# A change to a kernel

A Trainium2 kernel in raw Bass. Each change is traced through the code before it is run; then its result is given, and at the end why.

## The inputs

The reference program's inputs, by name, type and shape:

~~~text
L0_attn_x: float32 [4, 512, 128]
L0_attn_W_dq: float32 [64, 128]
L0_attn_W_uq: float32 [128, 64]
L0_attn_W_dkv: float32 [64, 128]
L0_attn_W_uk: float32 [128, 64]
L0_attn_W_uv: float32 [128, 64]
L0_attn_W_o: float32 [128, 128]
L0_ffn_router_w: float32 [128, 8]
L0_ffn_w0_kernel: float32 [8, 128, 688]
L0_ffn_w1_kernel: float32 [8, 128, 688]
L0_ffn_wo_kernel: float32 [8, 688, 128]
L1_attn_Wq: float32 [128, 128]
L1_attn_Wk: float32 [128, 128]
L1_attn_Wv: float32 [128, 128]
L1_attn_Wo: float32 [128, 128]
L1_attn_bo: float32 [128]
L1_ffn_Wr1: float32 [128, 32]
L1_ffn_br1: float32 [32]
L1_ffn_Wr2: float32 [32, 8]
L1_ffn_br2: float32 [8]
L1_ffn_Ws1: float32 [128, 512]
L1_ffn_bs1: float32 [512]
L1_ffn_Ws2: float32 [512, 128]
L1_ffn_bs2: float32 [128]
L1_ffn_We1: float32 [8, 128, 512]
L1_ffn_be1: float32 [8, 512]
L1_ffn_We2: float32 [8, 512, 128]
L1_ffn_be2: float32 [8, 128]
~~~

## The kernel

This version passes the check below. Parts that the changes do not touch are left out, as marked.

~~~python
from contextlib import ExitStack
import concourse.bass as bass
from concourse import mybir
F32 = mybir.dt.float32
F32R = mybir.dt.float32r
F16 = mybir.dt.float16
U32 = mybir.dt.uint32
I32 = mybir.dt.int32
BF16 = mybir.dt.bfloat16
ALU = mybir.AluOpType
ACT = mybir.ActivationFunctionType
AX = mybir.AxisListType.X
P = 128
BATCH, SEQ, C = 4, 512, 128
TOK = BATCH * SEQ
TILES = TOK // P
QT = SEQ // P
BLOCKS = TOK // 512
EPS = 1e-5
G, E = 8, 8
GTOK = TOK // G
CAP = (int(2.0 * GTOK / E) + 3) // 4 * 4
HID0 = 688
HCH = -(-HID0 // P)
HP = 8 * -(-HID0 // (8 * HCH))
HSZ = [min(HP, HID0 - HP * c) for c in range(HCH)]
SLOTS = E * CAP
# ... lines 28 to 31 left out
TURN = [2, 4]
RING0 = 4
EP = SLOTS // P
HID1 = 512
ICH = HID1 // P
E1 = E + 1
RH = C // 4
RING = 8
POOL_HEADS = 4
TOP = 2
STATIC = E
SLOTS1 = 256
# ... lines 44 to 49 stand in the diff
FIRST_SPARE = BLOCKS + TILE_ORDER.index(STATIC)
def spare_of(w):
    v = TILE_ORDER[w - BLOCKS] if w >= BLOCKS else 0
# ... lines 53 to 55 left out
def width(w):
    return 512 if w < BLOCKS else SLOTS1
PAIRS1 = TOP * TILES
# ... lines 59 to 65 stand in the diff
QUADS = NH // 4
UNITS = BATCH * QUADS
SCALE = float(HD) ** -0.5
# ... lines 69 to 79 left out
SPLIT_ORDER = [("up", e) for e in range(EARLY)] + [("router", 0), ("up", E)] + [("up", e) for e in range(EARLY, E)] + \
              [("down", E)] + [("down", e) for e in range(E)]
FIRST_DOWN = SPLIT_ORDER.index(("down", E))
SPLITS = len(SPLIT_ORDER)
CONST_PARTS = [("ident", P), ("upper", P), ("zeros", SEQ - P), ("mask_qk", P), ("mask_kq", P), ("rev", E),
               ("q_lo", 1), ("k_lo", 1), ("k_one", 1), ("iota", CAP),
               ("cols", P), ("token", TILES), ("below", E * E), ("e_slots", E), ("spare_slots", E), ("e_id", E),
               ("spare_id", SPARE)]
CONST_AT = {}
CONST_N = 0
for _name, _n in CONST_PARTS:
    CONST_AT[_name] = (CONST_N, CONST_N + _n)
    CONST_N += _n
def constants():
    import numpy as np
    t = np.zeros((P, CONST_N), np.float32)
    def part(name):
        a, b = CONST_AT[name]
        return t[:, a:b]
    row = np.arange(P)[:, None]
    col = np.arange(P)[None, :]
    part("ident")[:] = row == col
    part("iota")[:] = 1 + np.arange(CAP)
    part("upper")[:] = row < col
    part("mask_qk")[:] = np.where(col > row, NEG, 0.0)
    part("mask_kq")[:] = np.where(row > col, NEG, 0.0)
    part("cols")[:] = np.arange(P)
    part("token")[:] = P * np.arange(TILES)[None, :] + row
    part("below")[:] = (np.arange(E)[None, :] < np.arange(E)[:, None]).reshape(-1)
    part("e_slots")[:] = SLOTS1 * np.arange(E)
    part("spare_slots")[:] = SLOTS1 * (STATIC - 1 - np.arange(E))
    part("e_id")[:] = np.arange(E)
    part("spare_id")[:] = np.arange(SPARE)
    part("rev")[:] = E - np.arange(E)
# ... lines 114 to 118 left out
class Chain:
    def __init__(self, eng, sem):
        self.eng, self.sem, self.n, self.i, self.per = eng, sem, 0, None, 0
    def step(self, ins):
        self.need(self.mark(ins))
    def mark(self, ins):
        ins.then_inc(self.sem, 1)
        self.n += 1
        return self.n
    def need(self, n):
        self.eng.wait_ge(self.sem, n if self.i is None else self.i * self.per + n)
    def loop(self, i, per):
        self.i, self.per, self.start = i, per, self.n
# ... lines 132 to 135 left out
def program(nc, a, const, out):
    ctx = ExitStack()
    with ctx:
        where = {}
        def sb(name, shape, dt=F32):
            where[name] = -(-nc.sbuf_base // 32) * 32
            return ctx.enter_context(nc.sbuf_tensor(name, shape, dt))
        def over(name, under, skip, shape, dt):
            return nc.alloc_sbuf_tensor_at(name, shape, dt, offset=where[under] + skip)
        def sem(name):
            return ctx.enter_context(nc.semaphore(name))
        def sems(phase, names):
            return {n: sem(f"{phase}_{n}") for n in names.split()}
        K = sb("consts", [P, CONST_N])
        def const_part(name, rows=P):
            lo, hi = CONST_AT[name]
# ... lines 152 to 161 left out
        X = sb("X", [P, TILES, C])
        normed = sb("normed", [P, 2 * TOK])
        XN = normed[:, 0:TOK].rearrange("p (t c) -> p t c", t=TILES)
# ... lines 165 to 175 left out
        lg, ex, raw, eq, key, m1, rest, m2, place = [te("r_" + n) for n in
# ... lines 177 to 180 left out
        w1t, w2t, e2t, dent = [tt("t_" + n) for n in "w1 w2 e2 den".split()]
# ... lines 182 to 184 left out
        at = [(2 * HID0 + HCH * C) * n for n in range(2)]
        w_f = [warena[:, o:o + 2 * HID0].rearrange("p (k h) -> p k h", k=2) for o in at]
        wo_s = [warena[:, o + 2 * HID0:o + 2 * HID0 + HCH * C].rearrange("p (c m) -> p c m", c=HCH) for o in at]
        wide = sb("wide", [P, TILES, SLOTS])
        wide_r = over("wide_r", "wide", 0, [P, TILES, SLOTS], F32R)
        cmb = sb("cmb", [P, 4, SLOTS])
# ... lines 191 to 195 left out
        ei = sb("ei", [P, E, G, CAP])
        eo = sb("eo", [P, G, E, CAP])
# ... lines 198 to 218 left out
        h1 = eo_f[0:RH + 1, 0:TOK]
        wide_f = wide[:, :, :].rearrange("p t s -> p (t s)")
        def wide_part(k, n):
            return wide_f[:, 1024 * k:1024 * k + n]
        hid_h = over("hid_high", "wide", 0, [P, RING, 512], F32R)
        hid_f = over("hid_full", "wide", 4 * RING * 512, [P, RING, 512], F32)
# ... lines 225 to 239 stand in the diff
        spare_dl = [over(f"spare_dl{n}", u, o + 6144, [P, ICH, C], F32R) for n, (u, o) in enumerate(spare_at)]
        m_b = sb("m_b", [P, TILES + 1, E], BF16)
# ... lines 242 to 255 stand in the diff
                              ("uqT", KVL, C), ("woT0", C, C), ("mqT", C, C), ("keffT", KVL, C), ("veff", KVL, C),
                              ("be1_rows", E1 * ICH, P), ("be2_rows", E1, C)):
            awk[n] = eo_f[0:rows, at:at + cols]
# ... lines 259 to 271 left out
        nm = sb("nm", [4, 2, SEQ], F32R)
# ... lines 273 to 279 left out
        o_T = over("o_T", "nm", 0, [P, 4 * P], F32)
        o_rows = ei_f[:, TOK:2 * TOK].rearrange("p (t c) -> p t c", t=TILES)
        kvT_t = eo_f[:, 0:4 * 2 * C].rearrange("p (s k d h) -> p s k d h", s=4, k=2, d=HD)
# ... lines 283 to 288 stand in the diff
        otmp = sb("otmp", [P, 16, HD])
        prepared = [(uqT, KVL, C), (woT0, C, C), (wq_rep[:, :, 0:3, :], C, C), (mqT, C, C), (keffT, KVL, C), (veff, KVL, C),
                    (wk_rep[:, :, 0:3, :], C, C), (wv[:, :], C, C)] + \
# ... lines 292 to 295 left out
        B = [pairs[n // 2][:, n % 2, :] for n in range(8)]
# ... lines 297 to 302 left out
        table = B[4][:, (2 * TILES + 1) * E:(2 * TILES + 1) * E + TABLE]
        slot = experts_of(B[4], (2 * TILES + 1) * E + TABLE, TILES)
        gates_p, key_p = [experts_of(B[5], n * TILES * E, TILES) for n in range(2)]
# ... lines 306 to 327 stand in the diff
              sems("f1", F1), sems("at1", MX)]
        PH.append(dict(PH[3]))
        for half, s in enumerate(PH):
            s["half"] = half
# ... lines 332 to 345 stand in the diff
            return n + s["pass1"] * PER1[name]
        def projected(n):
            return 2 + n if isinstance(n, int) and n < 6 else 6
# ... lines 349 to 362 left out
        def nm_dmas(eng, s, units):
            for u, j in units:
                eng.wait_ge(s["nm"], u + 1)
# ... lines 366 to 369 left out
        def _(sp):
            sp.dma_start(IDENT, const[:, 0:P]).then_inc(ident_in, 16)
            xv = a["L0_attn_x"].rearrange("b (t p) c -> p (b t) c", p=P)
            for q in range(4):
                sp.dma_start(X[:, 4 * q:4 * q + 4, :], xv[:, 4 * q:4 * q + 4, :]).then_inc(x_in, 16)
# ... lines 375 to 399 left out
            def experts(s):
# ... lines 401 to 403 left out
                with sp.Fori(0, E // 2 - 1) as i:
                    for n in range(2):
                        sp.wait_ge(s["up"], HCH * (2 * i + n + 1))
                        load_up(n, 2 * i + n + 2)
                        sp.wait_ge(s["down"], 2 * i + n + 1)
# ... lines 409 to 414 left out
            def mixing(s):
                with sp.Fori(0, BATCH) as i:
# ... lines 417 to 420 left out
                          .then_inc(s["o_out"], 16)
                    sp.wait_ge(s["o_out"], 64 * i + 64)
                    rows = heads_d[bass.ds(i, 1), :, :, :].rearrange("b h s d -> (b h s d)")
# ... lines 424 to 433 stand in the diff
                    for dst, src in ((spare_uh, u1h), (spare_ul, u1l)):
                        sp.dma_start(dst[r][:, :].bitcast(F32), src[:, bass.ds(e, 1), :].rearrange("p e h -> p (e h)").bitcast(F32))\
                          .then_inc(s[f"sw{r}"], 16)
                    for dst, src in ((spare_dh, d1h), (spare_dl, d1l)):
# ... lines 438 to 467 stand in the diff
            sp.wait_ge(PH[2]["up"], HCH * E)
            for e in range(E):
                sp.dma_start(d1[:, e, :, :], a[f1 + "We2"][e].rearrange("(c p) o -> p c o", p=P)).then_inc(d1_in, 16)
# ... lines 471 to 474 left out
            for q in range(4):
                sp.wait_ge(PH[5]["x"], n1(PH[5], "x", q + 1))
                sp.dma_start(out.rearrange("b (t p) c -> p (b t) c", p=P)[:, 4 * q:4 * q + 4, :],
                             X[:, 4 * q:4 * q + 4, :]).then_inc(x_out, 16)
            sp.wait_ge(x_out, 64)
        @block.gpsimd
        def _(pool):
# ... lines 482 to 486 left out
            pool.memset(m_b[:, TILES, :], 0.0).then_inc(zeros_up, 1)
            def token_low(s):
                for q in range(BLOCKS):
                    pool.wait_ge(mx0["xh"], BLOCKS * s["pass"] + q + 1)
                    pool.wait_ge(ln["xt_ps"], BLOCKS * s["half"] + q + 1)
                    part = slice(4 * q, 4 * q + 4)
# ... lines 493 to 498 left out
            def low_parts(s):
# ... lines 500 to 515 left out
                def gate(t, half):
                    rows = wide_r[:, bass.ds(t, 2), :].bitcast(F32).rearrange("p t (e c) -> p t e c", e=E)
# ... lines 518 to 559 left out
                def step(u, j, first=False, last=False):
                    if not last:
                        products(u + 1, (j + 1) % 4)
                    if not first:
                        weigh(u - 1, (j + 3) % 4)
# ... lines 565 to 576 left out
            def bias_row(s):
                pool.memset(h1[RH:RH + 1, :], 1.0).then_inc(s["ones_row"], 1)
            def split_weights():
                for n in range(EARLY, SPLITS):
                    full, hi, lo = expert_weights(n)
                    pool.wait_ge(split_h, n + 1)
                    if n == EARLY + 6:
# ... lines 584 to 586 left out
                        pool.wait_ge(PH[3]["ones_row"], 1)
                    if n >= EARLY + 4:
                        pool.wait_ge(ln["xn"], TILES * PH[3]["half"] + (4 if n < EARLY + 6 else TILES))
                    pool.tensor_tensor(lo, full, hi.bitcast(F32), ALU.subtract).then_inc(split_l, 1)
                pool.wait_ge(split_l, SPLITS)
            def mixture1(s):
                for k in range(POOL_UNITS * ICH):
# ... lines 594 to 619 stand in the diff
            values(PH[1])
            token_low(PH[2])
            first_low(PH[2])
# ... lines 623 to 628 left out
        def _(act):
            roots = 0
            def norm_std(t0, t1):
                nonlocal roots
                roots += 1
                act.wait_ge(ln["var"], roots)
                act.activation(std[:, t0:t1], std[:, t0:t1], ACT.Sqrt).then_inc(ln["std"], 1)
            def norm_block(s, q):
                act.wait_ge(ln["xt_ps"], BLOCKS * s["half"] + q + 1)
                dst = XT if s["split"] is None else XTH
                act.activation(dst[:, 512 * q:512 * q + 512], B[q % 2], ACT.Copy).then_inc(ln["xt"], 1)
# ... lines 640 to 642 left out
            def rectify(s, q):
                act.wait_ge(s["h1_ps"], n1(s, "h1_ps", q + 1))
                act.activation(h1[0:RH, 512 * q:512 * q + 512], B[2 + q % 2][0:RH, :], ACT.Relu,
                               bias=br1c[:, 0:1]).then_inc(s["h1"], 1)
            def high_weights(first, last):
                for n in range(first, last):
                    full, hi, _ = expert_weights(n)
# ... lines 650 to 652 left out
            def take(k):
                dst, rows, cols = prepared[k]
# ... lines 655 to 659 left out
            def mixture0(s, first):
# ... lines 661 to 682 left out
                act.sem_inc(s["eo"], 2)
# ... lines 684 to 687 left out
                def high(c, i, n, first, last):
                    if c < 2:
                        rows, cc = ((HP, slice(0, HCH - 1)), (HSZ[-1], slice(HCH - 1, HCH)))[c]
# ... lines 691 to 782 left out
            def attention(s):
                norm(s)
                def hi(n, k):
# ... lines 786 to 794 left out
                def step(u, j, base, do):
                    n = base
                    for x in range(8):
                        kt, rp = x // 2, x % 2
                        q0 = P * kt
                        act.wait_ge(s["st"], 8 * u + x + 1)
                        act.activation(pt[:, kt, 2 * rp:2 * rp + 2, q0:SEQ], pairs[1 + rp][:, :, q0:SEQ],
                                       ACT.Exp, scale=SCALE).then_inc(s["exp"], 1)
                        if x in (0, 4) and "a" in do:
                            hi(n, x // 4)
                            n += 1
                        if x == 1 and "o" in do:
                            act.wait_ge(s["pv"], u)
                            act.activation(osb, B[7], ACT.Copy).then_inc(s["os"], 1)
                        if x == 2 and "m" in do:
                            max_hi(n, u + 1, (j + 1) % 4)
                            n += 1
# ... lines 812 to 829 left out
            def mixing(s):
# ... lines 831 to 843 left out
                def turned(b):
# ... lines 845 to 881 left out
        def _(dve):
# ... lines 883 to 910 left out
            def low_block(s, q):
                dve.wait_ge(ln["xt"], BLOCKS * s["half"] + q + 1)
                cols = slice(512 * q, 512 * q + 512)
# ... lines 914 to 918 left out
                dve.tensor_tensor(lg[:, :, :], lps, bc(top[:, :]), ALU.subtract).then_inc(s["shifted"], 1)
# ... lines 920 to 933 left out
            def mixture0(s, first):
# ... lines 935 to 969 left out
                with dve.Fori(0, E // 2) as i:
                    for n in range(2):
                        for c in range(HCH):
# ... lines 973 to 979 left out
                            dve.tensor_tensor(hid0_l[0:m, ring, :], hid0_f[0:m, ring, :], hid0_h[0:m, ring, :].bitcast(F32),
                                              ALU.subtract).then_inc(mx0["rest"], 1)
                            if c in TURN:
                                at = 4 * i + 2 * n + TURN.index(c)
                                dve.wait_ge(s["ct_ps"], at + 1)
# ... lines 985 to 994 left out
            def add_half(s, q, ps):
                dve.wait_ge(s["out"], q + 1)
                xq = X[:, 4 * q:4 * q + 4, :].rearrange("p t c -> p (t c)")
                ins = dve.scalar_tensor_tensor(xq, ps, 0.5, xq, ALU.mult, ALU.add)
                ins.then_inc(s["x"], 1)
                dve.wait_ge(s["x"], q + 1)
            COLS, TOKEN, E_SLOTS, SPARE_SLOTS, E_ID, SPARE_ID = [
                const_part(n) for n in "cols token e_slots spare_slots e_id spare_id".split()]
            BELOW = const_part("below").rearrange("p (e f) -> p e f", f=E)
            def places1(s):
                dve.wait_ge(s["ranked"], n1(s, "ranked", 1))
                count = ranks[:, TILES, :]
                ch.step(dve.tensor_scalar(spares[:, :], count, float(SLOTS1), None, ALU.is_gt))
# ... lines 1008 to 1016 left out
                ch.step(dve.tensor_tensor(slot, slot, bce(E_SLOTS), ALU.add))
                for m, at in ((m1, m1_p), (m2, m2_p)):
# ... lines 1019 to 1043 stand in the diff
                i = SPARE_ID.unsqueeze(2).to_broadcast([P, SPARE, E])
                dve.tensor_tensor(spare_to[:, :], spare_from[:, :], spares[:, :], ALU.add)
                ch.step(dve.tensor_tensor(spare_m[:, :, :], i, row(spare_from[:, :]), ALU.is_ge))
# ... lines 1047 to 1056 left out
                dve.tensor_reduce(be2o[:, :], spare_m[:, :, :], AX, ALU.add).then_inc(s["spare"], 1)
            def mixture1(s):
# ... lines 1059 to 1065 left out
                dve.tensor_tensor(m_b[:, 0:TILES, :], m1[:, :, :], m2[:, :, :], ALU.add).then_inc(s["m"], 1)
                places1(s)
                def low(w, c):
                    k = ICH * w + c
                    ring = k % RING
                    dve.wait_ge(s["silu"], n1(s, "silu", k + 1))
                    if c == ICH - 1:
                        dve.wait_ge(s["hi"], n1(s, "hi", w - POOL_UNITS + 1))
                    n = width(w)
                    dve.tensor_tensor(hid_l[:, ring, 0:n], hid_f[:, ring, 0:n], hid_h[:, ring, 0:n].bitcast(F32),
                                      ALU.subtract).then_inc(s["rest"], 1)
                def high(w):
                    k = ICH * w + ICH - 1
                    dve.wait_ge(s["silu"], n1(s, "silu", k + 1))
                    n = width(w)
                    dve.tensor_copy(hid_h[:, k % RING, 0:n], hid_f[:, k % RING, 0:n]).then_inc(s["hi"], 1)
# ... lines 1082 to 1084 left out
                def expert_out(w):
                    dve.wait_ge(s["down"], n1(s, "down", w + 1))
                    if w - BLOCKS >= 2:
                        dve.wait_ge(s["turned"], n1(s, "turned", w - 1))
                    if w == FIRST_SPARE:
                        dve.wait_ge(s["spare"], n1(s, "spare", 1))
                    dve.tensor_scalar(y_s[:, w % 2, :], B[6 + w % 2][:, 0:SLOTS1], bias(w), None, ALU.add).then_inc(s["ys"], 1)
                def take(w):
                    dve.wait_ge(s["turned"], n1(s, "turned", w + 1))
                    if w < BLOCKS:
                        xq = X[:, 4 * w:4 * w + 4, :].rearrange("p t c -> p (t c)")
# ... lines 1096 to 1104 stand in the diff
                def lows(w, between):
                    for c in range(ICH):
                        if c == ICH - 1:
# ... lines 1108 to 1126 left out
                dve.wait_ge(s["tanh"], n1(s, "tanh", 1))
                dve.tensor_scalar(w1t[:, :], e2t[:, :], 0.25, 0.25, ALU.mult, ALU.add)
                ch.step(dve.tensor_scalar(w2t[:, :], e2t[:, :], -0.25, 0.25, ALU.mult, ALU.add))
# ... lines 1130 to 1147 stand in the diff
                        norm_stats(4 * q, 4 * q + 4)
                if more:
                    norm_apply(TILES - 4, TILES, parts)
            def attention(s):
                def split(n, u, j, k):
                    dve.wait_ge(s["a_full"], n + 1)
                    dve.wait_ge(s["a_hi"], 2 * u + k + 1)
                    dst, lo = ((qs, Q_LO), (ks, K_LO))[k]
                    dve.scalar_tensor_tensor(dst[j], qk_hi[:, k, :].bitcast(F32), lo, B[projected(n)], ALU.mult, ALU.add)\
                       .then_inc(s["a_free"], 1)
                def max_lo(n, u, j):
                    dve.wait_ge(s["nm_hi"], u + 1)
                    dve.scalar_tensor_tensor(nm[:, 1, :], B[6][0:4, :], -1.0, nm[:, 0, :].bitcast(F32),
                                             ALU.mult, ALU.subtract).then_inc(s["nm"], 1)
                    dve.wait_ge(s["nm"], u + 1)
                    dve.sem_inc(s["a_free"], 1)
                def maxima(u, j, g):
                    r, blocks = MAXIMA[g]
                    dve.wait_ge(s["mx_ps"], NMAX * u + g + 1)
                    at = 0
                    for qt in blocks:
                        n = P * (qt + 1)
                        part = B[g % 2][:, at:at + n]
# ... lines 1171 to 1182 left out
                def heads_add(n, u, b, j):
                    dve.wait_ge(s["a_free"], n + 1)
                    o4 = otmp[:, :, :].rearrange("p (t r) d -> p t (r d)", r=4)
                    cols = slice(4 * HD * j, 4 * HD * (j + 1))
                    xs = X[:, bass.ds(4 * b, 4), cols]
                    dve.tensor_tensor(xs, xs, o4, ALU.add).then_inc(s["heads"], 1)
                def step(u, b, j, base, do):
                    n = base
                    for x in range(8):
                        if "b" in do:
                            maxima(u + 2, (j + 2) % 4, MAX_FIRST[x])
                        if x == 7 and "o" in do:
                            heads_add(n - 1, u - 1, b if j else b - 1, (j + 3) % 4)
                        if x in (1, 5) and "a" in do:
                            split(n, u + 3, (j + 3) % 4, x // 4)
                            n += 1
                        if x == 3 and "m" in do:
                            max_lo(n, u + 1, (j + 1) % 4)
                            n += 1
                        if x == 6 and "o" in do:
                            heads_out(n, u - 1)
                            n += 1
                        if "b" in do and x in MAX_SECOND:
                            maxima(u + 2, (j + 2) % 4, MAX_SECOND[x])
# ... lines 1207 to 1242 left out
                def step(u, j, score=True, exps=True, out=True):
                    last, summed = (j + 3) % 4, ch.n
                    if score:
                        dve.wait_ge(s["qkv"], u + 1)
                        if not (isinstance(u, int) and u < 2):
                            dve.wait_ge(s["sc_ps"], u - 1)
                        dve.tensor_tensor(*head_products(B[2 + j % 2][:, 0:(NH - POOL_HEADS) * HD], j, 0, NH - POOL_HEADS), ALU.mult).then_inc(s["made"], 1)
                    if exps:
                        dve.wait_ge(s["sc_ps"], u)
                        scores = B[4 + (j + 1) % 2][:, 0:NH * NH].rearrange("p (q k) -> p q k", q=NH)
                        top_of = ch.mark(dve.tensor_reduce(hmax[:, last, :], scores, AX, ALU.max))
                    if out:
                        ch.need(summed)
                        inverse = ch.mark(dve.reciprocal(hrec[:, (j + 2) % 4, :], hsum[:, (j + 2) % 4, :]))
                    if exps:
                        ch.need(top_of)
                        m3 = hmax[:, last, :].unsqueeze(2).to_broadcast([P, NH, NH])
                        dve.tensor_tensor(sc_t[:, last, :, :], scores, m3, ALU.subtract).then_inc(s["sub"], 1)
                    if out:
                        outputs(u - 2, (j + 2) % 4)
                        ch.need(inverse)
                        divide(u - 2, (j + 2) % 4)
                    if exps:
                        dve.wait_ge(s["ex"], u)
                        ch.mark(dve.tensor_reduce(hsum[:, last, :], pr_t[:, last, :, :], AX, ALU.add))
# ... lines 1268 to 1308 left out
        def _(pe):
# ... lines 1310 to 1320 left out
            def give(k):
                need, lhsT, rhs = gives[k]
                _, rows, cols = prepared[k]
# ... lines 1324 to 1343 left out
            def router(s, q):
# ... lines 1345 to 1350 left out
                cols = slice(512 * q, 512 * q + 512)
                parts(B[2 + q % 2][0:RH, :], wr1_h[:, :], wr1_l[:, :], XTH[:, cols], XTL[:, cols]).then_inc(s["h1_ps"], 1)
            def logits(s, q):
# ... lines 1354 to 1366 left out
            def mixture0(s, first):
# ... lines 1368 to 1407 left out
                def down(i, n, c):
# ... lines 1409 to 1471 left out
            def mixture1(s):
# ... lines 1473 to 1486 left out
                def inputs(w, c):
                    if w < BLOCKS:
                        cols = slice(512 * w, 512 * w + 512)
# ... lines 1490 to 1494 left out
                def up(w, c):
# ... lines 1496 to 1510 left out
                def down(w, c):
                    k = ICH * w + c
                    ring = k % RING
                    if c == 0 and w >= 2:
                        if w - 2 < BLOCKS:
                            pe.wait_ge(s["sh"], n1(s, "sh", w - 1))
                        else:
                            pe.wait_ge(s["ys"], n1(s, "ys", w - 1 - BLOCKS))
                    if w < POOL_UNITS:
                        pe.wait_ge(s["rest_s"], n1(s, "rest_s", k + 1))
                    else:
                        pe.wait_ge(s["rest"], n1(s, "rest", k - ICH * POOL_UNITS + 1))
# ... lines 1523 to 1531 left out
                    if c == ICH - 1:
                        ins.then_inc(s["down"], 1)
                def turn(w):
                    if w < BLOCKS:
                        pe.wait_ge(s["sh"], n1(s, "sh", w + 1))
                        src = shared_t[:, w, :]
                    else:
                        pe.wait_ge(s["ys"], n1(s, "ys", w - BLOCKS + 1))
                        src = y_s[:, w % 2, :]
                    if w > 0:
                        pe.wait_ge(s["taken"], n1(s, "taken", w))
                    for k in range(width(w) // P):
                        ins = pe.transpose(B[5][:, P * k:P * k + P], src[:, P * k:P * k + P], IDENT)
                    ins.then_inc(s["turned"], 1)
# ... lines 1546 to 1552 stand in the diff
                        pe.wait_ge(s["xl"], n1(s, "xl", v))
                    for k in range(ROWS1):
                        ins = pe.transpose(x_turned[:, P * k:P * k + P], x_t[:, r, k, :], IDENT)
                    ins.then_inc(s["xt"], 1)
# ... lines 1557 to 1559 left out
                def rank():
# ... lines 1561 to 1566 left out
                    ins.then_inc(s["ranked"], 1)
# ... lines 1568 to 1577 left out
                for n in range(PAIRS1):
                    if n % OH_CHUNK == 0:
                        pe.wait_ge(s["oh"], n1(s, "oh", n // OH_CHUNK + 1))
# ... lines 1581 to 1605 left out
            def attention(s):
# ... lines 1607 to 1626 left out
                def rows_scores(j, g):
# ... lines 1628 to 1630 left out
                    at = 0
# ... lines 1632 to 1637 left out
                def rows(u, j, g):
# ... lines 1639 to 1667 left out
                def step(u, b, j, base, do):
                    n = base
                    pe.wait_ge(s["a_free"], base)
                    pe.wait_ge(s["nm_dma"], 32 * (u + 1))
                    for x in range(8):
                        scores(u, j, x, (u + 2, (j + 2) % 4, MAX_FIRST[x]) if "b" in do else None)
                        if x == 0 and "a" in do:
                            project(n, b + 1 if j else b, (j + 3) % 4, 0)
                            n += 1
                        if x == 2 and "m" in do:
                            max_rows(n, u + 1, (j + 1) % 4)
                            n += 1
                        if x == 4 and "a" in do:
                            project(n, b + 1 if j else b, (j + 3) % 4, 1)
                            n += 1
                        if x == 6 and "o" in do:
                            heads_turn(n, u - 1)
                            n += 1
                        if "b" in do and x in MAX_SECOND:
                            rows(u + 2, (j + 2) % 4, MAX_SECOND[x])
                        if x < 2 and "o" in do:
                            weigh(u - 1, (j + 3) % 4, *WEIGH_LAST[x])
                        if x > 2:
                            weigh(u, j, *WEIGH[x - 3])
# ... lines 1692 to 1794 left out
~~~

## The check

Each version is built for the chip and then run in the instruction-level simulator with its race detector on. The run must end, and the outputs must be finite and agree with the reference within bounds. A version can fail by a data race, a semaphore race, a deadlock, NaN or inf, wrong values, a read of memory that it has not written, or a refusal by the build. The simulator fills memory that was never written with NaN and refuses most reads of bytes that still belong to an earlier tile.

## Change 1, to the kernel above

~~~diff
--- before.py
+++ after.py
@@ -44,6 +44,7 @@
 SPARE = TOP * TOK // SLOTS1 - 1
 ROWS1 = SLOTS1 // P
 X_RING = 4
+Y_RING = 4
 TABLE = (STATIC + SPARE) * SLOTS1 // P
 UNITS1 = BLOCKS + STATIC + SPARE
 TILE_ORDER = [0, 1] + [v for n in range(6) for v in (STATIC + 2 * n, STATIC + 2 * n + 1, 2 + n)] + list(range(STATIC + 12, STATIC + SPARE))
@@ -59,7 +60,6 @@
 POOL_UNITS = BLOCKS
 OH_CHUNK = 8
 SPARE_RING = 4
-GROUPS1 = 8
 NH = 16
 HD = C // NH
 KVL = 64
@@ -225,15 +225,16 @@
         hid_l = over("hid_low", "wide", 4 * RING * 512, [P, RING, 512], F32R)
         ei_f = ei[:, :, :, :].rearrange("p e g c -> p (e g c)")
         shared_t = cmb[:, :, :]
-        yk = over("y_rows", "cmb", 0, [P, 4, 4, C], F32)
+        yk = over("y_rows", "wide", 0, [P, BLOCKS, TOP, 4, C], F32)
         oh_b = over("slot_in", "ei", 0, [P, PAIRS1, P], F16)
         oh_a = over("slot_block", "ei", 8192, [P, PAIRS1, TABLE], F16)
-        y_t = over("y_turned", "ei", 0, [P, 2, ROWS1, C], F32)
+        y_t = over("y_turned", "ei", 0, [P, Y_RING, ROWS1, C], F32)
         x_t = over("x_rows", "ei", 12288, [P, X_RING, ROWS1, C], F32)
         xh = over("x_high", "ei", 18432, [P, 3, SLOTS1], F32R)
         xl = over("x_low", "ei", 21504, [P, 3, SLOTS1], F32R)
         y_s = over("y_cols", "ei", 4096, [P, 2, SLOTS1], F32)
-        spare_at = [("normed", 0), ("normed", 4 * TOK), ("cmb", 0), ("eo", 8192)]
+        sb("spare_first", [P, 4 * HID1])
+        spare_at = [("spare_first", 0), ("normed", 4 * TOK), ("cmb", 0), ("eo", 8192)]
         spare_uh = [over(f"spare_uh{n}", u, o, [P, HID1], F32R) for n, (u, o) in enumerate(spare_at)]
         spare_ul = [over(f"spare_ul{n}", u, o + 2048, [P, HID1], F32R) for n, (u, o) in enumerate(spare_at)]
         spare_dh = [over(f"spare_dh{n}", u, o + 4096, [P, ICH, C], F32R) for n, (u, o) in enumerate(spare_at)]
@@ -242,14 +243,12 @@
         pos_u = sb("pos_u", [P, PAIRS1], U32)
         idx_u = sb("idx_u", [P, TABLE], U32)
         spares, spare_from, spare_to, spare_off = [sb(n, [P, E]) for n in ("spares", "spare_from", "spare_to", "spare_off")]
-        spare_m, spare_m2 = [sb(n, [P, SPARE, E]) for n in ("spare_m", "spare_m2")]
-        spare_w = sb("spare_w", [P, SPARE, ICH, E])
         spare_f = sb("spare_f", [P, SPARE])
         spare_e = sb("spare_e", [P, SPARE], I32)
         be1o = sb("be1o", [P, SPARE, ICH])
         be2o = sb("be2o", [P, SPARE])
-        xn_d = nc.dram_tensor("xn_d", (TOK, C), F32).ap()
-        y_d = nc.dram_tensor("y_d", ((STATIC + SPARE) * SLOTS1, C), F32).ap()
+        xs_d = nc.dram_tensor("xs_d", ((STATIC + SPARE) * SLOTS1, C), F32).ap()
+        y_d = nc.dram_tensor("y_d", (TOP * TOK + 1, C), F32).ap()
         awk, at = {}, 0
         for n, rows, cols in (("dq", KVL, C), ("uq", C, KVL), ("dkv", KVL, C), ("uk", C, KVL), ("uv", C, KVL),
                               ("o", C, C), ("q1", C, C), ("k1", C, C), ("v1", C, C), ("o1", C, C),
@@ -283,6 +282,8 @@
         q_t = eo_f[:, 1024:1024 + 4 * POOL_HEADS * HD].rearrange("p (s c) -> p s c", s=4)
         sc_t = eo_f[:, 1536:1536 + 4 * NH * NH].rearrange("p (s q k) -> p s q k", s=4, q=NH)
         pr_t = eo_f[:, 2560:2560 + 4 * NH * NH].rearrange("p (s q k) -> p s q k", s=4, q=NH)
+        spare_m, spare_m2 = [over(n, "nm", 480 * k, [P, SPARE, E], F32) for k, n in enumerate(("spare_m", "spare_m2"))]
+        spare_w = over("spare_w", "nm", 960, [P, SPARE, ICH, E], F32)
         hmax, hsum, hrec = [sb(n, [P, 4, NH]) for n in ("hmax", "hsum", "hrec")]
         heads_d = nc.dram_tensor("heads_d", (BATCH, NH, SEQ, HD), F32).ap()
         orec = sb("orec", [P, 16])
@@ -306,22 +307,22 @@
         m12_p = experts_of(B[5], 2 * TILES * E, PAIRS1)
         m1_p, m2_p = [experts_of(B[5], n * TILES * E, TILES) for n in (2, 3)]
         b_p, a_p = [B[5][:, n * PAIRS1:(n + 1) * PAIRS1] for n in range(2)]
-        token_p = B[5][:, 2 * PAIRS1:2 * PAIRS1 + TILES]
-        at = 2 * PAIRS1 + TILES
+        token_p = B[5][:, 2 * PAIRS1:3 * PAIRS1]
+        at = 3 * PAIRS1
         b_up, a_up = [B[5][:, at + n * PAIRS1:at + (n + 1) * PAIRS1].bitcast(U32) for n in range(2)]
         pos_p = B[5][:, at + 2 * PAIRS1:at + 3 * PAIRS1]
         pre_p = B[4][:, (3 * TILES + 1) * E + TABLE:(3 * TILES + 1) * E + TABLE + E * E].rearrange("p (e f) -> p e f", f=E)
         from_p = B[4][:, (3 * TILES + 1) * E + TABLE + E * E:(3 * TILES + 1) * E + TABLE + E * E + E]
-        x_in, ident_in, const_in, aw_in, f0_in, f1_in, consts_up, zeros_up, x_out = [
-            sem(n) for n in "x_in ident_in const_in aw_in f0_in f1_in consts_up zeros_up x_out".split()]
+        x_in, ident_in, const_in, aw_in, f0_in, f1_in, consts_up, zeros_up, slots_zero, x_out = [
+            sem(n) for n in "x_in ident_in const_in aw_in f0_in f1_in consts_up zeros_up slots_zero x_out".split()]
         vec_self, pool_self = sem("vec_self"), sem("pool_self")
         prep_ps, prep_sb = sem("prep_ps"), sem("prep_sb")
         ln = sems("ln", "var std xn xt_ps xt xl")
         split_h, split_l, d1_in = sem("split_h"), sem("split_l"), sem("d1_in")
         mx0 = sems("mx0", "xh xlo w_in0 w_in1 wo_in0 wo_in1 wh wl oh ol m1 p1 m1c p2 gates gt cmb ei el hh rest")
         F0 = ("logits shifted ex disp disp_ps up gelu hid down eo eot_ps eot ct_ps ct out x")
-        F1 = ("xn_out ones_row h1_ps h1 logits shifted ex m ranked oh table idx spare dlt tanh up silu hi rest_s rest down "
-              "sh xg0 xg1 xg2 xg3 xt xh xl ys turned taken y_out0 y_out1 sw0 sw1 sw2 sw3 yg0 yg1 yg2 yg3 got x")
+        F1 = ("pos placed ones_row h1_ps h1 logits shifted ex m ranked oh table idx spare dlt tanh up silu hi rest_s rest down "
+              "sh xg0 xg1 xg2 xg3 xt xh xl ys turned taken y_out0 y_out1 y_out2 y_out3 sw0 sw1 sw2 sw3 yg0 yg1 yg2 yg3 x")
         AT = ("v_ps v va a_full a_hi a_free mx_ps mx nm_hi nm nm_dma st exp pv os heads")
         MX = "qkv_ps qkv prod made sc_ps sub ex pv_free pv o o_out rows ot_ps ot out_ps x"
         PH = [sems("f0a", F0), sems("at0", AT), sems("f0b", F0),
@@ -332,14 +333,15 @@
             s["split"] = {3: 0, 5: 1}.get(half)
             s["pass"] = {0: 0, 2: 1}.get(half)
             s["pass1"] = {3: 0, 5: 1}.get(half)
-        PER1 = dict(xn_out=64, ones_row=1, h1_ps=4, h1=4, logits=1, shifted=1, ex=1, m=1, ranked=1, oh=PAIRS1 // OH_CHUNK, table=1, idx=1,
+        PER1 = dict(pos=1, placed=16 * PAIRS1, ones_row=1, h1_ps=4, h1=4, logits=1, shifted=1, ex=1, m=1, ranked=1, oh=PAIRS1 // OH_CHUNK, table=1, idx=1,
                     spare=1, dlt=1, tanh=1, up=ICH * UNITS1, silu=ICH * UNITS1, hi=UNITS1 - POOL_UNITS, rest_s=ICH * POOL_UNITS,
                     rest=ICH * (UNITS1 - POOL_UNITS), down=UNITS1, sh=BLOCKS, xt=STATIC + SPARE, xh=STATIC + SPARE, xl=STATIC + SPARE,
                     ys=STATIC + SPARE, turned=UNITS1, taken=UNITS1,
-                    y_out0=16 * -(-(STATIC + SPARE) // 2), y_out1=16 * ((STATIC + SPARE) // 2),
-                    yg0=128, yg1=128, yg2=128, yg3=128, got=GROUPS1, x=BLOCKS)
+                    yg0=16 * TOP, yg1=16 * TOP, yg2=16 * TOP, yg3=16 * TOP, x=BLOCKS)
         for r in range(X_RING):
-            PER1[f"xg{r}"] = 16 * ROWS1 * len(range(r, STATIC + SPARE, X_RING))
+            PER1[f"xg{r}"] = 16 * len(range(r, STATIC + SPARE, X_RING))
+        for r in range(Y_RING):
+            PER1[f"y_out{r}"] = 16 * ROWS1 * len(range(r, STATIC + SPARE, Y_RING))
         for r in range(SPARE_RING):
             PER1[f"sw{r}"] = 64 * len(range(r, SPARE, SPARE_RING))
         def n1(s, name, n):
@@ -424,10 +426,6 @@
                     sp.dma_start(o_rows[:, bass.ds(4 * i, 4), :], rows.rearrange("(t p c) -> p t c", p=P, c=C))\
                       .then_inc(s["rows"], 16)
             def mixture1(s):
-                for q in range(BLOCKS):
-                    sp.wait_ge(ln["xn"], TILES * s["half"] + 4 * q + 4)
-                    sp.dma_start(xn_d.rearrange("(t p) c -> p t c", p=P)[:, 4 * q:4 * q + 4, :], XN[:, 4 * q:4 * q + 4, :])\
-                      .then_inc(s["xn_out"], 16)
                 def spare_weights(i):
                     r = i % SPARE_RING
                     e = sp.value_load(spare_e[0:1, i:i + 1], min_val=0, max_val=E - 1)
@@ -438,30 +436,46 @@
                         sp.dma_start(dst[r][:, :, :].rearrange("p c o -> p (c o)").bitcast(F32),
                                      src[:, bass.ds(e, 1), :, :].rearrange("p e c o -> p (e c o)").bitcast(F32))\
                           .then_inc(s[f"sw{r}"], 16)
-                def y_rows(v):
-                    sp.wait_ge(s["taken"], n1(s, "taken", BLOCKS + v + 1))
+                def x_rows(v):
+                    if v >= X_RING:
+                        sp.wait_ge(s["xt"], n1(s, "xt", v - X_RING + 1))
                     rows = slice(SLOTS1 * TILE_ORDER[v], SLOTS1 * (TILE_ORDER[v] + 1))
-                    sp.dma_start(y_d[rows, :].rearrange("(s p) c -> p s c", p=P), y_t[:, v % 2, :, :])\
-                      .then_inc(s[f"y_out{v % 2}"], 16)
+                    sp.dma_start(x_t[:, v % X_RING, :, :], xs_d[rows, :].rearrange("(s p) c -> p s c", p=P))\
+                      .then_inc(s[f"xg{v % X_RING}"], 16)
                 sp.wait_ge(s["spare"], n1(s, "spare", 1))
-                sp.wait_ge(s["xn_out"], n1(s, "xn_out", 16 * BLOCKS))
-                sp.wait_ge(ln["xt_ps"], BLOCKS * (s["half"] + 1))
                 spare_weights(0)
                 sp.wait_ge(s["up"], n1(s, "up", ICH * BLOCKS))
                 spare_weights(1)
                 sp.wait_ge(s["logits"], s["pass1"] + 1)
                 spare_weights(3)
+                sp.wait_ge(s["placed"], n1(s, "placed", 16 * PAIRS1))
+                for v in range(X_RING):
+                    x_rows(v)
                 sp.wait_ge(s["turned"], n1(s, "turned", BLOCKS))
                 spare_weights(2)
+                for v in range(X_RING, X_RING + 3):
+                    x_rows(v)
                 for v in range(STATIC + SPARE):
+                    if v + X_RING + 3 < STATIC + SPARE:
+                        x_rows(v + X_RING + 3)
                     done = spare_of(BLOCKS + v)
                     if done is not None and done + SPARE_RING < SPARE:
                         sp.wait_ge(s["down"], n1(s, "down", BLOCKS + v + 1))
                         spare_weights(done + SPARE_RING)
-                    y_rows(v)
+                for r in range(Y_RING):
+                    sp.wait_ge(s[f"y_out{r}"], n1(s, f"y_out{r}", PER1[f"y_out{r}"]))
+                for q in range(BLOCKS):
+                    for k in range(TOP):
+                        rows = slice(k * (TOK + 1) + 512 * q, k * (TOK + 1) + 512 * q + 512)
+                        sp.dma_start(yk[:, q, k, :, :], y_d[rows, :].rearrange("(t p) c -> p t c", p=P))\
+                          .then_inc(s[f"yg{q}"], 16)
             experts(PH[0])
             sp.dma_start(u1[:, 0:E, :], a[f1 + "We1"].rearrange("e c i -> c e i")).then_inc(f1_in, 16)
             sp.dma_start(u1[:, E, :], a[f1 + "Ws1"]).then_inc(f1_in, 16)
+            for n in range(0, TABLE, 2):
+                sp.dma_start(xs_d[P * n:P * n + 2 * P, :].rearrange("(s p) c -> p s c", p=P),
+                             K[:, CONST_AT["zeros"][0]:CONST_AT["zeros"][0] + 2 * C].rearrange("p (s c) -> p s c", s=2))\
+                  .then_inc(slots_zero, 16)
             maxima(PH[1])
             sp.wait_ge(PH[0]["down"], E)
             experts(PH[2])
@@ -594,26 +608,21 @@
                     pool.wait_ge(s["silu"], n1(s, "silu", k + 1))
                     pool.tensor_tensor(hid_l[:, k % RING, :], hid_f[:, k % RING, :],
                                        hid_h[:, k % RING, :].bitcast(F32), ALU.subtract).then_inc(s["rest_s"], 1)
+                pool.wait_ge(s["pos"], n1(s, "pos", 1))
+                if s["pass1"] == 0:
+                    pool.wait_ge(slots_zero, 16 * TABLE // 2)
+                for t in range(TILES):
+                    for k in range(TOP):
+                        col = TILES * k + t
+                        pool.indirect_dma_start(xs_d[:, :], bass.IndirectOffsetOnAxis(ap=pos_u[:, col:col + 1], axis=0),
+                                                XN[:, t, :], None).then_inc(s["placed"], 16)
                 pool.wait_ge(s["idx"], n1(s, "idx", 1))
-                pool.wait_ge(s["xn_out"], n1(s, "xn_out", 16 * BLOCKS))
                 for v in range(STATIC + SPARE):
-                    if v >= X_RING:
-                        pool.wait_ge(s["xt"], n1(s, "xt", v - X_RING + 1))
+                    pool.wait_ge(s["taken"], n1(s, "taken", BLOCKS + v + 1))
                     for k in range(ROWS1):
                         at = ROWS1 * TILE_ORDER[v] + k
-                        pool.indirect_dma_start(x_t[:, v % X_RING, k, :], None, xn_d[:, :],
-                                                bass.IndirectOffsetOnAxis(ap=idx_u[:, at:at + 1], axis=0))\
-                            .then_inc(s[f"xg{v % X_RING}"], 16)
-                pool.wait_ge(s["y_out0"], n1(s, "y_out0", 16 * -(-(STATIC + SPARE) // 2)))
-                pool.wait_ge(s["y_out1"], n1(s, "y_out1", 16 * ((STATIC + SPARE) // 2)))
-                for g in range(GROUPS1):
-                    if g >= 4:
-                        pool.wait_ge(s["got"], n1(s, "got", g - 3))
-                    for n in range(4):
-                        col = TILES * (n % 2) + 2 * g + n // 2
-                        pool.indirect_dma_start(yk[:, g % 4, n, :], None, y_d[:, :],
-                                                bass.IndirectOffsetOnAxis(ap=pos_u[:, col:col + 1], axis=0))\
-                            .then_inc(s[f"yg{g % 4}"], 16)
+                        pool.indirect_dma_start(y_d[:, :], bass.IndirectOffsetOnAxis(ap=idx_u[:, at:at + 1], axis=0),
+                                                y_t[:, v % Y_RING, k, :], None).then_inc(s[f"y_out{v % Y_RING}"], 16)
             token_low(PH[0])
             first_low(PH[0])
             low_parts(PH[0])
@@ -1019,25 +1028,26 @@
                     ins = dve.tensor_tensor(at, slot, m[:, :, :], ALU.mult)
                 ch.step(ins)
                 ch.step(dve.tensor_reduce(pos_p, m12_p, AX, ALU.add))
-                ch.step(dve.tensor_copy(pos_u[:, :], pos_p))
+                dve.tensor_copy(pos_u[:, :], pos_p).then_inc(s["pos"], 1)
+                dve.wait_ge(s["pos"], n1(s, "pos", 1))
                 dve.tensor_scalar(b_up, pos_u[:, :], P - 1, None, ALU.bitwise_and)
                 ch.step(dve.tensor_scalar(a_up, pos_u[:, :], 7, None, ALU.logical_shift_right))
                 dve.tensor_tensor(e2t[:, :], gate1[:, :], gate2[:, :], ALU.subtract).then_inc(s["dlt"], 1)
-                dve.tensor_copy(token_p, TOKEN)
+                dve.tensor_scalar(token_p[:, 0:TILES], TOKEN, float(-TOK), None, ALU.add)
+                dve.tensor_scalar(token_p[:, TILES:PAIRS1], TOKEN, 1.0, None, ALU.add)
                 dve.tensor_copy(a_p, a_up)
                 ch.step(dve.tensor_copy(b_p, b_up))
                 for n in range(0, PAIRS1, OH_CHUNK):
                     part = slice(n, n + OH_CHUNK)
-                    t = n % TILES
                     def each(v, cols):
                         return v.unsqueeze(2).to_broadcast([P, OH_CHUNK, cols])
                     def every(v, cols):
                         return v.unsqueeze(1).to_broadcast([P, OH_CHUNK, cols])
                     ch.step(dve.tensor_tensor(oh_a[:, part, :], every(COLS[:, 0:TABLE], TABLE), each(a_p[:, part], TABLE), ALU.is_equal))
-                    dve.tensor_tensor(oh_a[:, part, :], oh_a[:, part, :], each(token_p[:, t:t + OH_CHUNK], TABLE), ALU.mult)
+                    dve.tensor_tensor(oh_a[:, part, :], oh_a[:, part, :], each(token_p[:, part], TABLE), ALU.mult)
                     dve.tensor_tensor(oh_b[:, part, :], every(COLS, P), each(b_p[:, part], P), ALU.is_equal).then_inc(s["oh"], 1)
                 dve.wait_ge(s["table"], n1(s, "table", 1))
-                dve.tensor_copy(idx_u[:, :], table).then_inc(s["idx"], 1)
+                dve.tensor_scalar(idx_u[:, :], table, float(TOK), None, ALU.add).then_inc(s["idx"], 1)
             def spares1(s):
                 def row(v):
                     return v.unsqueeze(1).to_broadcast([P, SPARE, E])
@@ -1096,9 +1106,9 @@
                         dve.scalar_tensor_tensor(xq, B[5], 0.5, xq, ALU.mult, ALU.add).then_inc(s["taken"], 1)
                         return
                     v = w - BLOCKS
-                    if v >= 2:
-                        dve.wait_ge(s[f"y_out{v % 2}"], n1(s, f"y_out{v % 2}", 16 * (v // 2)))
-                    dve.tensor_copy(y_t[:, v % 2, :, :].rearrange("p s c -> p (s c)"), B[5][:, 0:SLOTS1]).then_inc(s["taken"], 1)
+                    if v >= Y_RING:
+                        dve.wait_ge(s[f"y_out{v % Y_RING}"], n1(s, f"y_out{v % Y_RING}", 16 * ROWS1 * (v // Y_RING)))
+                    dve.tensor_copy(y_t[:, v % Y_RING, :, :].rearrange("p s c -> p (s c)"), B[5][:, 0:SLOTS1]).then_inc(s["taken"], 1)
                 def inputs(w):
                     dve.wait_ge(s["xh"], n1(s, "xh", w - BLOCKS + 1))
                     dve.tensor_tensor(xl[:, w % 3, :], x_turned, xh[:, w % 3, :].bitcast(F32), ALU.subtract).then_inc(s["xl"], 1)
@@ -1130,18 +1140,16 @@
                 dve.wait_ge(s["taken"], n1(s, "taken", UNITS1))
                 more = s["half"] + 1 < len(PH)
                 for q in range(BLOCKS):
-                    for g in (2 * q, 2 * q + 1):
-                        dve.wait_ge(s[f"yg{g % 4}"], n1(s, f"yg{g % 4}", 64 * (g // 4 + 1)))
-                        for k, w in enumerate((w1t, w2t)):
-                            for n in range(2):
-                                t = 2 * g + n
-                                ins = dve.scalar_tensor_tensor(X[:, t, :], yk[:, g % 4, 2 * n + k, :], w[:, t:t + 1], X[:, t, :],
-                                                               ALU.mult, ALU.add)
-                            if k == 0:
-                                ch.step(ins)
-                        ins.then_inc(s["got"], 1)
-                    dve.wait_ge(s["got"], n1(s, "got", 2 * q + 2))
-                    dve.sem_inc(s["x"], 1)
+                    dve.wait_ge(s[f"yg{q}"], n1(s, f"yg{q}", 16 * TOP))
+                    for k, w in enumerate((w1t, w2t)):
+                        for n in range(4):
+                            t = 4 * q + n
+                            ins = dve.scalar_tensor_tensor(X[:, t, :], yk[:, q, k, n, :], w[:, t:t + 1], X[:, t, :],
+                                                           ALU.mult, ALU.add)
+                        if k == 0:
+                            ch.step(ins)
+                    ins.then_inc(s["x"], 1)
+                    dve.wait_ge(s["x"], n1(s, "x", q + 1))
                     if more:
                         if q > 0:
                             norm_apply(4 * q - 4, 4 * q, parts)
@@ -1546,7 +1554,7 @@
                 def turn_in(w):
                     v = w - BLOCKS
                     r = v % X_RING
-                    pe.wait_ge(s[f"xg{r}"], n1(s, f"xg{r}", 16 * ROWS1 * (v // X_RING + 1)))
+                    pe.wait_ge(s[f"xg{r}"], n1(s, f"xg{r}", 16 * (v // X_RING + 1)))
                     if v == 0:
                         pe.wait_ge(s["idx"], n1(s, "idx", 1))
                     else:
~~~

### Trace

**1. Diff in order.**
- Constants: adds `Y_RING = 4`, drops `GROUPS1`.
- SBUF: `yk` moves from `cmb` to `wide`; `y_t` grows to 4 slots in `ei`. A new `spare_first` replaces `normed`+0 for spare ring 0. `spare_m`, `spare_m2` and `spare_w` move over `nm`.
- DRAM: `xn_d` becomes `xs_d` (slot order), and `y_d` gets `TOP*TOK+1` rows (pair order).
- PSUM bank B[5]: `token_p` is 32 columns wide, later parts shift by 16.
- Semaphores: `pos`, `placed`, `slots_zero`, `y_out2`, `y_out3` come; `xn_out`, `got` go. `PER1` is rewritten.
- sp: drops `xn_out` and `y_rows`; adds `x_rows`, plain `yk` loads, zeroing of `xs_d`.
- pool: gathers become scatters into `xs_d` and `y_d`.
- DVE: signed token codes, `+TOK` on the table, a four-slot `take`, a combine per block.
- PE: `xg` counts 16 per tile.

**2. Sizes.** SPARE = 4096/256 − 1 = 15, so there are 23 tiles, TABLE = 46, PAIRS1 = 32. `ei` is 8·8·64·4 = 16384 bytes, with `eo` next. `y_t` is 4·2·128·4 = 4096 bytes at 0..4096, ending where `y_s` starts (4096..6144). `x_t` is unchanged at 12288..16384. `yk` is 4·2·4·128·4 = 16384 bytes, half of `wide` (32768). `spare_first` is 8192 bytes, and its last part starts at 6144 and takes 2048. Over `nm` (4096 bytes): 0..480, 480..960, 960..2880. These fit. Net growth is 8192 − 2880 = 5312 bytes per partition; the total cannot be formed from the printed lines.

**3. Index codes.** For k=0 `token_p` is token − 2048, in −2048..−1; for k=1 it is token + 1, in 1..2048. `oh_a` is F16; is −2048 exact? Fp16 has 11 significant bits, so every integer up to 2048 in magnitude is exact. After `float(TOK)` is added, k=0 gives token and k=1 gives token + 2049. An empty slot gives 2048, never negative for the U32 copy. The loads use `k * (TOK + 1) + 512 * q`; the last row is 2049 + 2047 = 4096, inside 4097 rows. Only row 2048 is skipped.

**4. B[5] columns.** `token_p` is 64..96, `b_up` 96..128, `a_up` 128..160, `pos_p` 160..192. `m12_p` starts at column 256. The overlap is with `gates_p`/`key_p` (0..256), as `pos_p` at 144..176 had before; the DVE steps using them are left out. The operands are legal: `token_p` is fp32 in PSUM, and `oh_a` times `token_p` has one PSUM input. The `pos` increment and wait replace a `ch.step`, so `pos_u` is complete before `b_up` reads it.

**5. Filling `xs_d`.** The zeroing loop runs n = 0, 2, .., 44: 23 DMAs, 368 increments. The wait is `16 * TABLE // 2` = 368. The source is 256 of the 384 `zeros` columns. Is K loaded by then? `experts(PH[0])` comes first on sp and waits for `up`, downstream of routing; the load of K is left out. Pool then scatters 32 tiles, 16 each: 512, equal to `placed=16 * PAIRS1`. XN is complete, since `pos` comes from DVE, the engine of the norm. `x_rows(0)` waits for all of `placed`. In the second pass an empty slot may hold an old token, finite and routed to row 2048.

**6. `xg` ring.** v=0: 16 on `xg0`, PE waits 16. v=4 waits `xt` ≥ 1, then 16 more, PE waits 32. v=22 is r=2, its sixth load, 96; `PER1` is 16·6. No two loads in flight share a semaphore.

**7. sp deadlock.** After `placed`, tiles 0..3 load; sp waits for 4 blocks turned, loads spare 2, then tiles 4..6 with `xt` ≥ 1, 2, 3. Spare 2 is used at v=5 and is issued before those waits. Loop v=2: `x_rows(9)` needs `xt` ≥ 6, then `down` of v=2, then spare 4, which is used at v=8. Turning v=5 needs no spare 4. The last load, v=22, is issued at loop index 15. PE's look-ahead is partly left out, but would have to exceed four tiles to close a cycle.

**8. y ring.** Pool waits `taken` ≥ 4+v+1 and sends two scatters on `y_out{v%4}`. `take` at v=4 waits 32, v=20 waits 160; the full count is 192 for r=0..2 and 160 for r=3, as in `PER1`. `y_t` covers old `oh_b` bytes, whose PE reads end before `table`, hence before `idx`.

**9. Removed waits.** `xn_out` and `xt_ps` guarded XN against spare 0. Spare 0 now uses `spare_first`; spare 1 starts at 4·TOK = 8192 bytes in `normed`, past XN. XN is next written by the following norm, after `yg`, hence after `placed`.

**10. `yk` over `wide`.** It covers `hid_h`. The last `down` precedes `ys`, `turned`, `taken` and `y_out`, so PE reads are done. The other side: could the next phase write `wide` while DVE still reads `yk[:, 3]`? `norm_apply(0, 4)` runs at q=1, so block 0 can start. The mixing buffers and act's mixing prologue are left out. If act norms all four blocks first, as `attention` does with `norm(s)`, the last `norm_apply` follows every `yk` read; the printed lines do not settle it.

**11. `nm` overlay.** `nm` serves attention (PH[1]) and `o_T` serves mixing (PH[4]); `spare_m` serves PH[3] and PH[5]. The phases are joined through X.

**12. Scatter overlap.** The `xs_d` indices are unique slots, so the 32 unordered scatters touch disjoint rows. For `y_d`, 5888 − 4096 = 1792 slots are empty and all target row 2048, from scatters of neighbouring v with no wait between them. The Trainium skill's DMA page says a repeated scatter index leaves one writer's data, and that two DMAs on one queue are not ordered. Row 2048 is never read, so values are safe. Whether the detector counts these writes, or takes a scatter to cover the whole tensor, the code does not show. This stays the main doubt.

**13. Combine.** `yg{q}` gets 2·16 = 32, as waited. k=0 is stepped before k=1 reads X; `x` comes from the last instruction and is waited for.

**14. Weighing.** Counts, indices and ring reuse agree. Ranked doubts: unordered writes to dump row 2048, then `yk` against mixing's use of `wide`, then 5312 bytes of growth. The riskiest new access is the `y_d` scatter followed by the load, closed by `sp.wait_ge(s[f"y_out{r}"], ...)` over all four rings. The forecast is a pass, with a data race as the main alternative.

Verdict before the run: it passes the check (chance of passing: 64 in 100).

### Result

The version failed with a data race.

~~~text
RaceCondition: Single-core race (core 0)
WRITE(y_d) without proper synchronization with prior op WRITE(y_d) that updates f1_y_out0 to 16, but this WRITE only waited on f1_y_out0 >= 0. Both are SDMA packets (numbered per (queue, engine) ring, over the whole run, in the order their producers registered them): prior is packets on SWDGE queue 0 (qPoolDynamic) engines 0,1,2,3,4,5,6,7,8,9,10,11,12,13,14,15 (#32 on engine 0); current is packets on SWDGE queue 0 (qPoolDynamic) engines 0,1,2,3,4,5,6,7,8,9,10,11,12,13,14,15 (#33 on engine 0): the two DMAs spray these bytes over their engines differently (or the simulator does not know which en [cut]
Prior Instruction I-1810 :  PL DMACopy out=[dt.float32@y_d_set:[[128, 4097], [1, 128]]] in=[dt.float32@y_turned_74_set:[[1024, 128], [1, 128]], dt.uint32@idx_u_set:[[46, 128], [1, 1]], R[Pool_last_index_1808]] queue=qPoolDynamic mode=Copy oob_is_err=True cce_op=AluOpType.bypass single_packet=False ant_dge_precooked=False  update:S[f1_y_out0]+=16
Current Instruction I-1813 :  PL DMACopy out=[dt.float32@y_d_set:[[128, 4097], [1, 128]]] in=[dt.float32@y_turned_74_set+128:[[1024, 128], [1, 128]], dt.uint32@idx_u_set+1:[[46, 128], [1, 1]], R[Pool_last_index_1811]] queue=qPoolDynamic mode=Copy oob_is_err=True cce_op=AluOpType.bypass single_packet=False ant_dge_precooked=False  update:S[f1_y_out0]+=16
~~~

## Trying a fix

Step 12 found this fault. I-1810 and I-1813 are both halves of tile 0, `at` 0 and 1, scattered into `y_d` on `y_out0` with no wait between them; empty slots of both can name dump row 2048. A repair must order each scatter after the previous one's completion.

~~~diff
--- before.py
+++ after.py
@@ -622,4 +622,9 @@
                     for k in range(ROWS1):
                         at = ROWS1 * TILE_ORDER[v] + k
+                        prev = ROWS1 * v + k - 1
+                        if prev >= 0:
+                            u = prev // ROWS1
+                            pool.wait_ge(s[f"y_out{u % Y_RING}"],
+                                         n1(s, f"y_out{u % Y_RING}", 16 * (ROWS1 * (u // Y_RING) + prev % ROWS1 + 1)))
                         pool.indirect_dma_start(y_d[:, :], bass.IndirectOffsetOnAxis(ap=idx_u[:, at:at + 1], axis=0),
                                                 y_t[:, v % Y_RING, k, :], None).then_inc(s[f"y_out{v % Y_RING}"], 16)
~~~

Each `y_d` scatter now follows the full count of the one before, so any two are ordered through Pool. The counts are 16 and 32 for v=0 and reach 176 for the first half of v=22, within `PER1`. The waits depend only on DMAs already issued, so they add no deadlock. The `xs_d` scatters name unique rows and raised no message. Remaining risks are `yk` over `wide` against the next phase, and faults later in the run. Chance of passing: 70 in 100.

The patched version stopped with an error in the simulator.

~~~text
ValueError: indirect scatter repeats destination indices within one instruction (index: positions) {2048: [20, 21, 22, 23, 24, 25, 26, 27, 28, 29, 30, 31, 32, 33, 34, 35, 36, 37, 38, 39, 40, 41, 42, 43, 44, 45, 46, 47, 48, 49, 50, 51, 52, 53, 54, 55, 56, 57, 58, 59, 60, 61, 62, 63, 64, 65, 66, 67, 68, 69, 70, 71, 72, 73, 74, 75, 76, 77, 78, 79, 80, 81, 82, 83, 84, 85, 86, 87, 88, 89, 90, 91, 92, 93, 94, 95, 96, 97, 98, 99, 100, 101, 102, 103, 104, 105, 106, 107, 108, 109, 110, 111, 112, 113, 114, 115, 116, 117, 118, 119, 120, 121, 122, 123, 124, 125, 126, 127]} with different data: trn2 keeps one unpredictable writer; destination indices must be unique within an indirect DMA
~~~

### A second try, on top of the first

The race message is gone, and a fault that it hid now shows: the first try ordered the scatters but left repeats within one. Positions 20 to 127 of one scatter all name row 2048. An empty slot has table value 0, and `dve.tensor_scalar(idx_u[:, :], table, float(TOK), None, ALU.add)` turns every 0 into 2048. Their `y_t` data differ, and no wait fits inside one DMA. Step 12 took the unread row for safe, but the simulator requires unique indices where the data differ. A repair can give each partition its own dump row. Real codes are -2048..-1 and 1..2048, so `table == 0` marks exactly the empty slots. Adding 2049 + p there gives rows 4097..4224, past every real row. Different scatters still share these rows, so the waits stay.

~~~diff
--- before.py
+++ after.py
@@ -249,5 +249,5 @@
         be2o = sb("be2o", [P, SPARE])
         xs_d = nc.dram_tensor("xs_d", ((STATIC + SPARE) * SLOTS1, C), F32).ap()
-        y_d = nc.dram_tensor("y_d", (TOP * TOK + 1, C), F32).ap()
+        y_d = nc.dram_tensor("y_d", (TOP * TOK + 1 + P, C), F32).ap()
         awk, at = {}, 0
         for n, rows, cols in (("dq", KVL, C), ("uq", C, KVL), ("dkv", KVL, C), ("uk", C, KVL), ("uv", C, KVL),
@@ -285,4 +285,6 @@
         spare_m, spare_m2 = [over(n, "nm", 480 * k, [P, SPARE, E], F32) for k, n in enumerate(("spare_m", "spare_m2"))]
         spare_w = over("spare_w", "nm", 960, [P, SPARE, ICH, E], F32)
+        dump_f = over("dump_f", "nm", 2880, [P, TABLE], F32)
+        dump_row = over("dump_row", "nm", 3072, [P, 1], F32)
         hmax, hsum, hrec = [sb(n, [P, 4, NH]) for n in ("hmax", "hsum", "hrec")]
         heads_d = nc.dram_tensor("heads_d", (BATCH, NH, SEQ, HD), F32).ap()
@@ -1053,5 +1055,8 @@
                     dve.tensor_tensor(oh_b[:, part, :], every(COLS, P), each(b_p[:, part], P), ALU.is_equal).then_inc(s["oh"], 1)
                 dve.wait_ge(s["table"], n1(s, "table", 1))
-                dve.tensor_scalar(idx_u[:, :], table, float(TOK), None, ALU.add).then_inc(s["idx"], 1)
+                dve.tensor_scalar(dump_row[:, :], TOKEN[:, 0:1], float(TOK + 1), None, ALU.add)
+                ch.step(dve.tensor_scalar(dump_f[:, :], table, 0.0, None, ALU.is_equal))
+                ch.step(dve.scalar_tensor_tensor(dump_f[:, :], dump_f[:, :], dump_row[:, 0:1], table, ALU.mult, ALU.add))
+                dve.tensor_scalar(idx_u[:, :], dump_f[:, :], float(TOK), None, ALU.add).then_inc(s["idx"], 1)
             def spares1(s):
                 def row(v):
~~~

An empty slot on partition p now becomes row 4097 + p, unique within a scatter; `y_d` has 4225 rows. Both passes share the code. The two scratch tensors take 2880..3064 and 3072..3076 of the 4096 bytes of `nm`, beside `spare_w`, so SBUF does not grow. `idx` still comes after both reads of `table`. The risks are an unprinted use of `nm` and the untested part of the run. Chance of passing: 73 in 100.

The patched version passed the check.

The run confirms unique rows and ordered scatters together, not either patch alone; the patched version was not run on a chip. It cures both faults but adds more order than needed: all `y_d` scatters of a pass run one after another, because different scatters still share the 128 dump rows. So the first try's "must order each scatter after the previous one's completion" is too strict. With a dump row per slot no two scatters of a pass would name one row, as with the `xs_d` scatters, which passed without such waits. The first try's "reach 176" is not the largest count: the last wait, for the first half of tile 22, is 176, but the waits for the second halves of tiles 20 and 21 are 192, which is also within `PER1`.

## Why change 1 failed

Two rules decide the case. The first stands in the race message: a write to `y_d` without synchronization with a prior write to the same bytes is a race. It was reported although no load reads the dump row. The second stands in the next message: the indices of one indirect scatter must be unique where the data differ. No semaphore wait can go between two writes of one DMA, so ordering the scatters meets only the first rule.

Before the change, both hazards were absent. `y_rows` stored each tile to its own 256 slot rows of `y_d` with a plain DMA, empty slots included. The indirect DMAs were gathers, in which empty slots could repeat only a source row. Pair order gave many slots one destination.

By the code and the Trainium skill's DMA page, a chip would lose only writes to row 2048, which the `yk` loads skip, so only the checker objects (not run on a chip).

The trace in hindsight. Step 12 had the first fault in hand: "all target row 2048, from scatters of neighbouring v with no wait between them". It set it aside with "Row 2048 is never read, so values are safe". Safe values answer neither a race check nor a rule on unique indices. The reported pair is closer than step 12 said: two halves of one tile, in one `for k in range(ROWS1)` body.

Step 12 also cited the rule on a repeated scatter index, but asked only how the detector would treat it, not whether the simulator would refuse the scatter.

The shared row between unordered scatters and the repeated index within one were both certain without routing data. Step 12 counted 1792 empty slots and step 2 counted 46 columns, which hold 128 slots each. At least fourteen columns must contain an empty slot, so two of them are issued within three columns of each other, closer than the four-tile ring orders. With more empty slots than columns, some column must hold at least two. The refusal also names "different data", which the count does not settle: empty slots of `xs_d` are zero in the first pass and may hold old tokens in the second, as step 5 says.

Step 14 ranked this doubt first and still forecast a pass. The recounted ring totals, index codes and sizes in steps 2 to 8 hold.

To carry over. When a gather becomes a scatter whose padding entries share one dump row, check whether separate scatters holding padding are ordered and whether one scatter repeats an index; that the row is never read protects the values, not either check.
